# A change to a kernel

A Trainium2 kernel in Tile. Each change is traced through the code before it is run; then its result is given, and at the end why.

## The inputs

The reference program's inputs, by name, type and shape:

~~~text
x: float32 [16, 1024, 128]
adj: int32 [16, 1024, 1024]
L0_gnn_kernel_1: float32 [128, 256]
L0_gnn_bias_1: float32 [256]
L0_gnn_gamma_1: float32 [256]
L0_gnn_beta_1: float32 [256]
L0_gnn_kernel_2: float32 [256, 128]
L0_gnn_bias_2: float32 [128]
L0_gnn_gamma_2: float32 [128]
L0_gnn_beta_2: float32 [128]
L1_gnn_W: float32 [128, 128]
L1_gnn_a: float32 [256]
L2_gnn_a_0: float32 [128, 1]
L2_gnn_a_1: float32 [128, 1]
L2_gnn_a_2: float32 [128, 1]
L2_gnn_a_3: float32 [128, 1]
L3_gnn_W: float32 [128, 128]
L3_gnn_a: float32 [256, 1]
~~~

## The kernel

This version passes the check below. Parts that the changes do not touch are left out, as marked.

~~~python
from contextlib import ExitStack
import concourse.bass as bass
import concourse.tile as tile
from concourse import mybir
from concourse.masks import make_identity
from concourse._compat import with_exitstack
F32 = mybir.dt.float32
F32R = mybir.dt.float32r
BF16 = mybir.dt.bfloat16
I32 = mybir.dt.int32
U16 = mybir.dt.uint16
F16 = mybir.dt.float16
AF = mybir.ActivationFunctionType
ALU = mybir.AluOpType
AX = mybir.AxisListType
PSUM = bass.MemoryType.PSUM
P = 128
NEG = -(2.0**100)
MASKED = -(2.0**98)
LOWEST = -3.0e38
FAR = 2.0**100
OPEN = 2.0**98
# ... lines 23 to 29 stand in the diff
STEPS_APART = 9
LN_EPS = 1e-5
BN_EPS = 1e-3
@with_exitstack
def gnn_stack(ctx: ExitStack, tc: tile.TileContext, x, adj, k1, b1, g1, be1, k2, b2, g2, be2,
              w1, a1, e0, e1, e2, e3, w3, a3, out):
    nc = tc.nc
    B, N, D = x.shape
    NB = N // P
    C0 = k1.shape[1]
    CB = C0 // P
    HW = 512
    NH = N // HW
    HB = HW // P
    WX = D + 1
    WG = HW // WX
    const = ctx.enter_context(tc.tile_pool(name="const", bufs=1))
# ... lines 47 to 50 left out
    def ps_small(name):
        return ps_big(name)[:, :HW]
    ident = const.tile([P, P], F32, name="ident")
    make_identity(nc, ident)
    ident_h = const.tile([P, P], F16, name="ident_h")
    nc.vector.tensor_copy(ident_h, ident)
    ones = const.tile([P, P], F32, name="ones")
    nc.vector.memset(ones, 1.0)
    mhalf = const.tile([P, NB], F32, name="mhalf")
    nc.vector.memset(mhalf, -0.5)
    bn2 = const.tile([P, 2], F32, name="bn2")
    flag = const.tile([1, 1], I32, name="flag")
# ... lines 63 to 69 stand in the diff
        dst = pool.tile([P, P], F32, name=name)
        nc.vector.tensor_copy(dst, t[:, :P])
        return dst
    def people_weights(sp, tag=""):
        k1_sb = sp.tile([P, C0], F32, name=f"k1_sb{tag}")
        nc.scalar.dma_start(k1_sb, k1)
        k2_sb = sp.tile([P, CB, P], F32, name=f"k2_sb{tag}")
        nc.scalar.dma_start(k2_sb, k2.rearrange("(cb c) o -> c cb o", c=P))
        cols1 = sp.tile([P, 3, CB], F32, name=f"cols1{tag}")
        for n, v in enumerate((b1, g1, be1)):
            nc.scalar.dma_start(cols1[:, n, :], v.rearrange("(cb c) -> c cb", c=P))
        cols2 = sp.tile([P, 3], F32, name=f"cols2{tag}")
# ... lines 82 to 93 stand in the diff
    nc.scalar.dma_start(w3_sb, w3)
    a1_sb = sp.tile([P, 2], F32, name="a1_sb")
    nc.scalar.dma_start(a1_sb, a1.rearrange("(t o) -> o t", o=P))
    a3_sb = sp.tile([P, 2], F32, name="a3_sb")
    nc.scalar.dma_start(a3_sb, a3.rearrange("(t o) u -> o (t u)", o=P))
    edge = const.tile([P, 4], F32, name="edge")
    for n, v in enumerate((e0, e1, e2, e3)):
        nc.scalar.dma_start(edge[:, n : n + 1], v)
    edge_n = const.tile([P, 1], F32, name="edge_n")
    nc.vector.tensor_scalar_mul(edge_n, edge[:, 0:1], -1.0)
    w1t = transposed(sp, w1_sb, "w1t")
    w3t = transposed(sp, w3_sb, "w3t")
    def score_weights(w_in_out, w_out_in, a_sb, name):
# ... lines 107 to 111 left out
        cols = const.tile([P, 1], F32, name=f"{name}_c")
        nc.vector.tensor_copy(cols, t[:, 1:2])
        wide = const.tile([P, P], F32, name=f"{name}_w")
        nc.vector.tensor_scalar_mul(wide, ones, cols)
        ext_p = const.tile([P, WX + 1], F32, name=f"{name}_xp")
# ... lines 117 to 120 left out
        nc.vector.tensor_scalar_mul(wide_p, ones, ext_p[:, P + 1 : P + 2])
        sq = sp.tile([P, P], F32, name=f"{name}_sq")
        nc.vector.tensor_tensor(sq, w_in_out, w_in_out, ALU.mult)
        t = ps_small(f"{name}_norm")
        nc.tensor.matmul(t[:, :P], ones, sq, start=True, stop=True)
        norm = sp.tile([P, 1], F32, name=f"{name}_n")
        nc.vector.tensor_reduce(norm, t[:, :P], AX.X, ALU.max)
# ... lines 128 to 137 stand in the diff
        for n in range(NB):
            nc.vector.bn_stats(st[:, n, :], xs[:, n, :])
# ... lines 140 to 146 stand in the diff
        nc.vector.scalar_tensor_tensor(sh, mv[:, :, 0], -1.0, rstd, ALU.mult, ALU.mult)
        return rstd, sh
    banks.close()
    with tc.tile_pool(name="bank", bufs=2, space=PSUM) as bank, \
            tc.tile_pool(name="pair", bufs=3, space=PSUM) as pair, tc.tile_pool(name="pf", bufs=2) as pf, tc.tile_pool(name="pf_a", bufs=4 * NB) as pf_a, \
            tc.tile_pool(name="pf_t", bufs=2 * NB) as pf_t:
        def rows_of(t):
            return t.rearrange("p (k d) -> p k d", d=D)
        def ps_bank(name, dtype=F32, cols=HW):
            return bank.tile([P, cols], dtype, tag="bank", name=name)
        def in_halves(dst, src, w):
            hi, lo = dst[:, :, :w], dst[:, :, w : 2 * w]
            nc.scalar.activation(hi, src, AF.Copy, scale=1.0 / LEFT)
            nc.vector.scalar_tensor_tensor(lo, hi, -LEFT, src, ALU.mult, ALU.add)
# ... lines 161 to 163 left out
        def bring(b, res):
            res["x"] = pf.tile([P, N], F32, tag="xb", bufs=3, name=f"xb{b}")
            nc.sync.dma_start(rows_of(res["x"]), x[b].rearrange("(k p) d -> p k d", p=P))
            res["a"] = []
            for j in range(NB):
                a = pf_a.tile([P, N], F16, tag="a", name=f"a{b}_{j}")
                nc.gpsimd.dma_start(a, adj[b, j * P : (j + 1) * P, :])
                res["a"].append(a)
        def load(b, res, behind):
            xb = res["x"]
            x3 = rows_of(xb)
            with tc.issue_after(behind) if behind else ExitStack():
                rstd, sh = normed(x3, pf, f"a{b}")
# ... lines 177 to 183 stand in the diff
            res["h"] = hx
        def turned(b, res):
            deg = pf.tile([P, NB], F32, tag="deg", name=f"deg{b}")
            res["at"] = []
            for i in range(NB):
                t = ps_bank(f"at{b}_{i}", F16, N)
                for j in range(NB):
                    nc.tensor.transpose(t[:, j * P : (j + 1) * P],
                                        res["a"][j][:, i * P : (i + 1) * P], ident_h)
                at = pf_t.tile([P, N], F16, tag="at", name=f"att{b}_{i}")
                nc.scalar.activation(at, t, AF.Square, accum_out=deg[:, i : i + 1])
                res["at"].append(at)
                nc.sync.dma_start(at_far[b][i], at)
# ... lines 197 to 202 stand in the diff
                nc.tensor.matmul(acc, left[m][:, n * P : (n + 1) * P], right[:, m, :],
                                 start=(m == 0), stop=(m == NB - 1))
        def first_product(b, res):
            r = pf.tile([P, NB, D], F32, tag="r", name=f"r{b}")
            count = pf.tile([P, NB], F32, tag="count", name=f"count{b}")
            for c in range(0, NB, 2):
                t = pair.tile([P, 2, HW], F32, tag="pair", name=f"racc{b}_{c}")
                for k in range(2):
                    product(t[:, k, : 2 * D + 1], res["a"], c + k, res["h"])
                last = joined(r[:, c : c + 2], t, D)
                nc.vector.tensor_tensor(count[:, c : c + 2], res["deg"][:, c : c + 2], t[:, :, 2 * D],
                                        ALU.subtract)
            res["last"] = last
            many = pf.tile([P, NB], F32, tag="many", name=f"many{b}")
# ... lines 217 to 277 stand in the diff
    t = ps_small("odd_ps")
    nc.tensor.transpose(t[:1, :P], odd_p, ident)
# ... lines 280 to 287 stand in the diff
                nc.gpsimd.tensor_scalar_add(v, var, BN_EPS)
                rs = pn.tile([P, n], F32, name=f"{name}_r")
                nc.gpsimd.tensor_tensor(rs, v, mhalf[:, :n], ALU.pow)
                return rs
            mv1 = pn.tile([P, CB, 2], F32, name="mv1")
            for cb in range(CB):
                nc.vector.bn_aggr(mv1[:, cb, :], st1[:, cb, :, :].rearrange("p n s -> p (n s)"))
            mean1 = pn.tile([P, CB], F32, name="mean1")
            nc.vector.tensor_tensor(mean1, mv1[:, :, 0], cols1[:, 0, :], ALU.add)
            s1 = pn.tile([P, CB], F32, name="s1")
            nc.vector.tensor_tensor(s1, rstd_of(mv1[:, :, 1], CB, "bn1"), cols1[:, 1, :], ALU.mult)
            v1 = pn.tile([P, CB], F32, name="v1")
            nc.vector.tensor_tensor(v1, cols1[:, 0, :], mean1, ALU.subtract)
            nc.vector.tensor_tensor(v1, v1, s1, ALU.mult)
            nc.vector.tensor_tensor(v1, v1, cols1[:, 2, :], ALU.add)
            kc_ps, u_ps = ps_small("kc_ps"), ps_small("u_ps")
            for cb in range(CB):
                k1s = pn.tile([P, P], F32, name=f"k1s{cb}")
# ... lines 306 to 311 left out
            kc = pn.tile([P, P], F32, name="kc")
# ... lines 313 to 316 left out
            for b in range(B):
# ... lines 318 to 325 left out
                people = people_of(b, pnx)
                nc.scalar.copy(people, t)
                done(b, people)
            mv2 = pn.tile([P, 2], F32, name="mv2")
            nc.vector.bn_aggr(mv2, st2.rearrange("p n s -> p (n s)"))
            mean2 = pn.tile([P, 1], F32, name="mean2")
            nc.vector.tensor_tensor(mean2, mv2[:, 0:1], cols2[:, 0:1], ALU.add)
            nc.vector.tensor_tensor(bn2[:, 0:1], rstd_of(mv2[:, 1:2], 1, "bn2"), cols2[:, 1:2], ALU.mult)
            c2 = pn.tile([P, 1], F32, name="c2")
            nc.vector.tensor_tensor(c2, cols2[:, 0:1], mean2, ALU.subtract)
            nc.vector.tensor_tensor(c2, c2, bn2[:, 0:1], ALU.mult)
            nc.vector.tensor_tensor(bn2[:, 1:2], c2, cols2[:, 2:3], ALU.add)
    def general():
        xg = [arm.enter_context(tc.tile_pool(name=f"keep{b}", bufs=1)).tile([P, N], F32, name=f"xg{b}")
              for b in range(B)]
# ... lines 341 to 347 stand in the diff
            for n in range(NB):
                nc.vector.bn_stats(st[:, n, :], xs[:, n, :])
            for n in range(NB):
                nc.vector.bn_aggr(mv[:, n, :], st[:, n, :])
            va = pool.tile([P, NB], F32, tag="ln_va", name=f"va_{tagged}")
            nc.gpsimd.tensor_scalar_add(va, mv[:, :, 1], LN_EPS)
            rstd = pool.tile([P, NB], F32, tag="ln_rs", name=f"rs_{tagged}")
            nc.gpsimd.tensor_tensor(rstd, va, mhalf, ALU.pow)
            sh = pool.tile([P, NB], F32, tag="ln_sh", name=f"sh_{tagged}")
            nc.vector.scalar_tensor_tensor(sh, mv[:, :, 0], -1.0, rstd, ALU.mult, ALU.mult)
            h = pool.tile([P, NB, D], F32, tag="h", bufs=h_bufs, name=f"h_{tagged}")
            for n in range(NB):
                nc.scalar.activation(h[:, n, :], xs[:, n, :], AF.Relu,
                                     bias=sh[:, n : n + 1], scale=rstd[:, n : n + 1])
            return h
        qt = sp.tile([NB, B, P], F32, name="qt")
        with tc.tile_pool(name="pa", bufs=2) as pa, tc.tile_pool(name="pa_rows", bufs=10) as rows:
            def load(b):
                xb = pa.tile([P, NB, D], F32, tag="xb", name=f"xb{b}")
# ... lines 367 to 369 left out
                    a = rows.tile([P, N], I32, tag="adj", name=f"adj{b}_{j}")
# ... lines 371 to 380 left out
            for b in range(B):
# ... lines 382 to 424 left out
                for cb in range(CB):
                    for hf in range(NH):
# ... lines 427 to 429 left out
                        nc.vector.bn_stats(st1[:, cb, b * NH + hf, :], t)
                gacc = ps_big(f"gacc{b}")
                for i in range(NB):
                    for hf in range(NH):
                        nc.tensor.matmul(gacc[:, hf * HW : (hf + 1) * HW], r[:, i, :],
                                         wt[i][:, hf * HW : (hf + 1) * HW],
                                         start=(i == 0), stop=(i == NB - 1))
                nc.scalar.copy(xg[b], gacc)
                t = ps_small(f"qt{b}")
                nc.tensor.transpose(t[:NB, :P], q, ident)
                nc.vector.tensor_copy(qt[:, b, :], t[:NB, :P])
        def spread_q(b, u, pool):
            qx = pool.tile([NB, NB, P], F32, tag="qx", name=f"qx{b}")
# ... lines 443 to 449 stand in the diff
        code_p = arm.enter_context(tc.tile_pool(name="code", bufs=2 * NB))
        def attend(b, layer, values, score, finish):
            sums = pb.tile([P, NB], F32, tag="sums", name=f"sums{b}_{layer}")
            tops = pb.tile([P, NB], F32, tag="tops", name=f"tops{b}_{layer}")
            pts = {}
            def turn(n, p):
                hf, k = divmod(n, HB)
                if k == 0:
                    pts[hf] = pb.tile([P, NB, HW], F32, tag="pt", name=f"pt{b}_{layer}_{hf}")
                t = ps_big(f"ptp{b}_{layer}_{n}")
                for m in range(NB):
                    nc.tensor.transpose(t[:, m * P : (m + 1) * P], p[:, m * P : (m + 1) * P], ident)
                nc.scalar.copy(pts[hf][:, :, k * P : (k + 1) * P], t.rearrange("p (m n) -> p m n", n=P))
            def gather(hf):
                acc = ps_small(f"acc{b}_{layer}_{hf}")
                for m in range(NB):
                    nc.tensor.matmul(acc, values[:, m, :], pts[hf][:, m, :],
                                     start=(m == 0), stop=(m == NB - 1))
                ot = pb.tile([P, HW], F32, tag="ot", name=f"ot{b}_{layer}_{hf}")
                nc.scalar.copy(ot, acc)
                t = ps_small(f"on{b}_{layer}_{hf}")
                for k in range(HB):
                    nc.tensor.transpose(t[:, k * P : (k + 1) * P], ot[:, k * P : (k + 1) * P], ident)
                sl = slice(hf * HB, (hf + 1) * HB)
                rc = pb.tile([P, HB], F32, tag="rc", name=f"rc{b}_{layer}_{hf}")
                nc.vector.reciprocal(rc, sums[:, sl])
                finish(hf, t.rearrange("p (k d) -> p k d", d=D), rc, tops[:, sl])
            last = None
            for n in range(NB + 1):
# ... lines 479 to 485 left out
                last = (n, p)
# ... lines 487 to 505 left out
        def gat(b, layer, xs, codes, weights, masked, finish):
# ... lines 507 to 510 left out
            src = pb.tile([P, NB], F32, tag="src", name=f"src{b}_{layer}")
# ... lines 512 to 528 left out
            dst = pb.tile([P, N], F32, tag="ht", bufs=3, name=f"dst{b}_{layer}")
# ... lines 530 to 541 left out
        def add_people(b):
            xb = rows.tile([P, N], F32, tag="z", bufs=4, name=f"xc{b}")
# ... lines 544 to 550 left out
        def layers(b):
            add_people(b)
            xs = xg[b].rearrange("p (k d) -> p k d", d=D)
# ... lines 554 to 556 left out
                    a = rows.tile([P, N], I32, tag="adj", name=f"ad{b}_{n}")
# ... lines 558 to 571 left out
            def score2(n, top, tagged):
                c = codes(n)
                hk = pb.tile([P, 4, P], F32, tag="hk", name=f"hk{tagged}")
                for k in range(4):
                    nc.scalar.activation(hk[:, k, :], ht[:, n * P : (n + 1) * P], AF.Copy,
                                         scale=edge[:, k : k + 1])
# ... lines 578 to 602 left out
            def finish3(hf, o, rc, top):
# ... lines 604 to 609 left out
                xh = xs[:, hf * HB : (hf + 1) * HB, :]
                nc.vector.scalar_tensor_tensor(m, m, -1.0, xh, ALU.add, ALU.add)
                nc.vector.scalar_tensor_tensor(xh, y, 0.0, m, ALU.max, ALU.add)
                nc.sync.dma_start(
                    out[b, hf * HW : (hf + 1) * HW, :].rearrange("(k p) d -> p k d", p=P), xh)
            yield from gat(b, 3, xs, codes, gat3, ALU.is_le, finish3)
        behind = 6
        running, b = [], 0
        while running or b < B:
            if b < B and len(running) < 2 and (not running or running[0][1] > behind):
                running.append([layers(b), 0])
                b += 1
            for r in list(running):
# ... lines 623 to 650 stand in the diff
    HW = 512
    NH = N // HW
    HB = HW // P
    WX = D + 1
    WS = D + 2
    WG = HW // WS
    with ExitStack() as ctx:
        big = ctx.enter_context(tc.tile_pool(name="big_p", bufs=3, space=PSUM))
        small = ctx.enter_context(tc.tile_pool(name="small_p", bufs=2, space=PSUM))
        pc = ctx.enter_context(tc.tile_pool(name="pc", bufs=2))
        wide_at = pc.tile([1, 2 * B], F32, bufs=1, name="wide_at")
# ... lines 662 to 668 left out
        def ps_small(name):
            return small.tile([P, HW], F32, tag="small", name=name)
# ... lines 671 to 674 left out
        def norm(b, layer, xs, res):
            tg = f"{b}_{layer}"
            st = pc.tile([P, NB, 6], F32, tag="ln_st", bufs=3, name=f"st{tg}")
            mv = pc.tile([P, NB, 2], F32, tag="ln_mv", bufs=3, name=f"mv{tg}")
# ... lines 679 to 682 left out
            va = pc.tile([P, NB], F32, tag="ln_va", name=f"va{tg}")
# ... lines 684 to 690 left out
            for n in range(NB):
                nc.scalar.activation(h[:, n, :], xs[:, n, :], AF.Relu,
                                     bias=sh[:, n : n + 1], scale=rstd[:, n : n + 1])
# ... lines 694 to 701 left out
        def gat(b, layer, xs, weights, finish):
            w, wsrc = weights
            tg = f"{b}_{layer}"
            res = {}
            yield from norm(b, layer, xs, res)
            ht = res["ht"]
            wx = pc.tile([P, NB, WS], F32, tag="wx", name=f"wx{tg}")
# ... lines 709 to 720 left out
            tj = pc.tile([P, NB], F32, tag="tj", name=f"tj{tg}")
# ... lines 722 to 727 left out
            sr = pc.tile([P, N], F32, tag="sr", bufs=2, name=f"sr{tg}")
# ... lines 729 to 745 left out
            uv = pc.tile([P, 2, NB], F32, tag="uv", name=f"uv{tg}")
            nc.scalar.activation(uv[:, 0, :], nt, AF.Exp, bias=top[:, 0:1], scale=-1.0)
            nc.scalar.activation(uv[:, 1, :], nt, AF.Exp, bias=slope_top, scale=-SLOPE)
            nc.vector.tensor_scalar_mul(uv, uv, LEFT * LEFT)
            z = pc.tile([P, NB], F32, tag="z", name=f"z{tg}")
            nc.vector.tensor_scalar(z, s, top[:, 0:1], None, ALU.subtract)
            zl = pc.tile([P, NB], F32, tag="zl", name=f"zl{tg}")
            nc.vector.scalar_tensor_tensor(zl, z, SLOPE, z, ALU.mult, ALU.max)
            row = pc.tile([P, 2, NB], F32, tag="row", name=f"row{tg}")
            nc.vector.tensor_tensor(row[:, 0, :], z, zl, ALU.subtract)
            nc.vector.scalar_tensor_tensor(row[:, 1, :], z, SLOPE, zl, ALU.mult, ALU.subtract)
            nc.scalar.activation(row, row, AF.Exp)
# ... lines 758 to 782 stand in the diff
                nc.vector.scalar_tensor_tensor(px[:, :, WX:], px[:, :, :WX], -LEFT, f, ALU.mult, ALU.add)
                pieces.append(px)
                yield
            def products(hf):
                yy = y_tile(f"yy{tg}_{hf}")[:, : HB * 2 * WX].rearrange("p (k c) -> p k c", c=2 * WX)
                for k in range(HB):
                    i = hf * HB + k
                    t = ps_big(f"av{tg}_{i}").rearrange("p (n c) -> p n c", c=HW)
                    for n in range(2):
                        for j in range(NB):
                            nc.tensor.matmul(t[:, n, : 2 * WX], parts[hf][n][j][:, k * P : (k + 1) * P], pieces[n][:, j, :],
                                             start=(j == 0), stop=(j == NB - 1))
                    nc.scalar.mul(yy[:, k, :], t[:, 0, : 2 * WX], row[:, 0, i : i + 1])
# ... lines 796 to 809 left out
        def attend(b, layer, values, score, finish):
# ... lines 811 to 813 left out
            def turn(n, p):
                hf, k = divmod(n, HB)
                if k == 0:
                    pts[hf] = pc.tile([P, NB, HW], F32, tag="pt", bufs=1, name=f"pt{b}_{layer}_{hf}")
                t = ps_big(f"ptp{b}_{layer}_{n}")
                for m in range(NB):
                    nc.tensor.transpose(t[:, m * P : (m + 1) * P], p[:, m * P : (m + 1) * P], ident)
                nc.scalar.copy(pts[hf][:, :, k * P : (k + 1) * P], t.rearrange("p (m n) -> p m n", n=P))
            def gather(hf):
                acc = ps_small(f"acc{b}_{layer}_{hf}")
                for m in range(NB):
                    nc.tensor.matmul(acc, values[:, m, :], pts[hf][:, m, :],
                                     start=(m == 0), stop=(m == NB - 1))
                ot = pc.tile([P, HW], F32, tag="ot", bufs=2, name=f"ot{b}_{layer}_{hf}")
                nc.scalar.copy(ot, acc)
                t = ps_small(f"on{b}_{layer}_{hf}")
                for k in range(HB):
                    nc.tensor.transpose(t[:, k * P : (k + 1) * P], ot[:, k * P : (k + 1) * P], ident)
                sl = slice(hf * HB, (hf + 1) * HB)
# ... lines 833 to 863 stand in the diff
                for k in range(HB):
                    n = hf * HB + k
                    nc.vector.scalar_tensor_tensor(xs[:, n, :], o[:, k, :D], rc[:, k : k + 1],
                                                   xs[:, n, :], ALU.mult, ALU.add)
            yield from gat(b, 1, xs, gat1, added)
            res = {}
            yield from norm(b, 2, xs, res)
            h, ht = res["h"], res["ht"]
            hk = pc.tile([P, N], F32, tag="ht", bufs=5, name=f"hk{b}")
# ... lines 873 to 882 stand in the diff
                                     ht[:, hf * HW : (hf + 1) * HW], start=True, stop=True)
                y = y_tile(f"z{tagged}")[:, :N]
                nc.vector.tensor_tensor_reduce(y, t, mask, 1.0, HIGHEST, ALU.add, ALU.min, accum_out=low)
                nc.vector.scalar_tensor_tensor(y, y, SLOPE, y, ALU.mult, ALU.min)
                nm = pc.tile([P, 1], F32, tag="nm", bufs=8, name=f"nm{tagged}")
                nc.vector.scalar_tensor_tensor(nm, low, SLOPE, low, ALU.mult, ALU.min)
                return y, nm
            yield from attend(b, 2, h, score2, added)
            def finish3(hf, o, rc):
                y = pc.tile([P, HB, D], F32, tag="ot", bufs=2, name=f"y{b}_{hf}")
                for k in range(HB):
                    nc.vector.tensor_scalar_mul(y[:, k, :], o[:, k, :D], rc[:, k : k + 1])
                m = pc.tile([P, HB, D], F32, tag="ot", bufs=2, name=f"m{b}_{hf}")
                nc.vector.tensor_scalar_min(m, y, 0.0)
                nc.scalar.activation(m, m, AF.Exp)
                xh = xs[:, hf * HB : (hf + 1) * HB, :]
                nc.vector.scalar_tensor_tensor(m, m, -1.0, xh, ALU.add, ALU.add)
                nc.vector.scalar_tensor_tensor(xh, y, 0.0, m, ALU.max, ALU.add)
                nc.sync.dma_start(
                    out[b, hf * HW : (hf + 1) * HW, :].rearrange("(k p) d -> p k d", p=P), xh)
# ... lines 903 to 909 stand in the diff
                r[1] += 1
                if next(r[0], r) is r:
                    running.remove(r)
        wide = pc.tile([1, 1], F32, bufs=1, name="wide")
        nc.vector.tensor_reduce(wide, wide_at, AX.X, ALU.max)
        nc.vector.tensor_copy(flag, wide)
_INS = ['x', 'adj', 'L0_gnn_kernel_1', 'L0_gnn_bias_1', 'L0_gnn_gamma_1', 'L0_gnn_beta_1',
        'L0_gnn_kernel_2', 'L0_gnn_bias_2', 'L0_gnn_gamma_2', 'L0_gnn_beta_2', 'L1_gnn_W', 'L1_gnn_a',
        'L2_gnn_a_0', 'L2_gnn_a_1', 'L2_gnn_a_2', 'L2_gnn_a_3', 'L3_gnn_W', 'L3_gnn_a']
def kernel(**inputs):
# ... lines 920 to 926 left out
    for name in _INS:
        a = _np.ascontiguousarray(inputs[name])
        arrays[f"in_{name}_dram"] = a
        args.append(nc.dram_tensor(f"in_{name}_dram", a.shape, _mybir.dt.from_np(a.dtype), kind="ExternalInput").ap())
    shape = inputs['x'].shape
    args.append(nc.dram_tensor("out_0_dram", shape, _mybir.dt.float32, kind="ExternalOutput").ap())
# ... lines 933 to 936 left out
~~~

## The check

Each version is built for the chip and then run in the instruction-level simulator with its race detector on. The run must end, and the outputs must be finite and agree with the reference within bounds. A version can fail by a data race, a semaphore race, a deadlock, NaN or inf, wrong values, a read of memory that it has not written, or a refusal by the build. The simulator fills memory that was never written with NaN and refuses most reads of bytes that still belong to an earlier tile. Tile gives a tile its slot at its first write; tiles of one tag take their slots in the order in which the code first writes them, while other ready work may be reordered; a deadlock over slots is found when the kernel is built.

## Change 1, to the kernel above

~~~diff
--- before.py
+++ after.py
@@ -23,7 +23,6 @@
 HIGHEST = 3.0e38
 SLOPE = 0.2
 LEFT = 2.0**11
-UP = 2.0**10
 MOST = 31.0
 WIDEST = 10.0
 STREAMS = 4
@@ -63,7 +62,10 @@
     far = ctx.enter_context(tc.tile_pool(name="far", bufs=1, space=bass.MemoryType.DRAM))
     g_far = [far.tile([P, N], F32, name=f"g_far{b}") for b in range(B)]
     at_far = [far.tile([NB, P, N], F16, name=f"at_far{b}") for b in range(B)]
-    people_far = [far.tile([P, N], F32, name=f"people_far{b}") for b in range(B)]
+    plain = ExitStack()
+    kept = plain.enter_context(tc.tile_pool(name="kept", bufs=1))
+    q_keep = kept.tile([P, B, NB], F32, name="q_keep")
+    people = [kept.tile([P, P], F32, name=f"people{n}") for n in range(3)]
     def transposed(pool, src, name):
         t = ps_small(f"{name}_ps")
         nc.tensor.transpose(t[:, :P], src, ident)
@@ -82,12 +84,10 @@
         for n, v in enumerate((b2, g2, be2)):
             nc.scalar.dma_start(cols2[:, n : n + 1], v.rearrange("(c o) -> c o", o=1))
         k1t = [transposed(sp, k1_sb[:, cb * P : (cb + 1) * P], f"k1t{cb}{tag}") for cb in range(CB)]
-        st1 = sp.tile([P, CB, B * NH, 6], F32, name=f"st1{tag}")
-        return k1_sb, k2_sb, k1t, cols1, cols2, st1
+        return k1_sb, k2_sb, k1t, cols1, cols2
     stat = ExitStack()
     sp = stat.enter_context(tc.tile_pool(name="stat", bufs=1))
     first = people_weights(sp)
-    k1_sb, st1 = first[0], first[5]
     w1_sb = sp.tile([P, P], F32, name="w1_sb")
     nc.scalar.dma_start(w1_sb, w1)
     w3_sb = sp.tile([P, P], F32, name="w3_sb")
@@ -128,10 +128,14 @@
         return (ext, wide), (ext_p, wide_p), norm
     gat1, gat1_p, norm1 = score_weights(w1t, w1_sb, a1_sb, "gat1")
     gat3, gat3_p, norm3 = score_weights(w3_sb, w3t, a3_sb, "gat3")
-    q_all = sp.tile([B, N], F32, name="q_all")
-    odd = sp.tile([P, 2 * B * NB + 2], F32, name="odd")
+    odd = sp.tile([P, 3 * B * NB + 2], F32, name="odd")
     for n, norm in enumerate((norm1, norm3)):
-        nc.vector.tensor_scalar(odd[:, 2 * B * NB + n : 2 * B * NB + n + 1], norm, MOST**2 / D, None, ALU.is_gt)
+        nc.vector.tensor_scalar(odd[:, 3 * B * NB + n : 3 * B * NB + n + 1], norm, MOST**2 / D, None, ALU.is_gt)
+    gram_r = sp.tile([P, 2 * D + 2], F32, name="gram_r")
+    gram_g = sp.tile([P, 2 * D + 5], F32, name="gram_g")
+    for t in (gram_r, gram_g):
+        nc.gpsimd.memset(t, 0.0)
+    centre = sp.tile([P, D], F32, name="centre")
     def normed(xs, pool, tagged):
         st = pool.tile([P, NB, 6], F32, tag="ln_st", name=f"st_{tagged}")
         mv = pool.tile([P, NB, 2], F32, tag="ln_mv", name=f"mv_{tagged}")
@@ -140,7 +144,7 @@
         for n in range(NB):
             nc.vector.bn_aggr(mv[:, n, :], st[:, n, :])
         va = pool.tile([P, NB], F32, tag="ln_va", name=f"va_{tagged}")
-        nc.gpsimd.tensor_scalar_add(va, mv[:, :, 1], LN_EPS)
+        nc.gpsimd.tensor_scalar(va, mv[:, :, 1], LN_EPS, LEFT**-2, ALU.add, ALU.mult)
         rstd = pool.tile([P, NB], F32, tag="ln_rs", name=f"rs_{tagged}")
         nc.gpsimd.tensor_tensor(rstd, va, mhalf, ALU.pow)
         sh = pool.tile([P, NB], F32, tag="ln_sh", name=f"sh_{tagged}")
@@ -177,7 +181,14 @@
             for n in range(NB):
                 nc.scalar.activation(x3[:, n, :], x3[:, n, :], AF.Identity, bias=sh[:, n : n + 1],
                                      scale=rstd[:, n : n + 1])
-            nc.vector.tensor_scalar(xb, xb, 0.0, LEFT, ALU.max, ALU.mult)
+            if b == 0:
+                nc.vector.tensor_scalar_max(xb, xb, 0.0)
+                t = ps_bank("centre_ps")
+                for n in range(NB):
+                    nc.tensor.matmul(t[:, :D], ones, x3[:, n, :], start=(n == 0), stop=(n == NB - 1))
+                nc.scalar.activation(centre, t[:, :D], AF.Copy, scale=1.0 / N)
+            nc.vector.scalar_tensor_tensor(x3, x3, 0.0, centre.unsqueeze(1).to_broadcast([P, NB, D]),
+                                           ALU.max, ALU.subtract)
             hx = pf.tile([P, NB, 2 * D + 1], F16, tag="hx", name=f"hx{b}")
             in_halves(hx, x3, D)
             nc.gpsimd.memset(hx[:, :, 2 * D :], 1.0)
@@ -197,6 +208,9 @@
             rdeg = pf.tile([P, NB], F32, tag="rdeg", name=f"rdeg{b}")
             nc.vector.tensor_scalar_max(rdeg, deg, 0.5)
             nc.vector.reciprocal(rdeg, rdeg)
+            nc.vector.tensor_scalar_mul(rdeg, rdeg, LEFT)
+            o = (2 * B + b) * NB
+            nc.vector.tensor_scalar(odd[:, o : o + NB], deg, 0.5, None, ALU.is_lt)
             res["deg"], res["rdeg"] = deg, rdeg
         def product(acc, left, n, right):
             for m in range(NB):
@@ -217,61 +231,74 @@
             nc.vector.tensor_scalar(many, res["deg"], N + 0.5, None, ALU.is_gt)
             nc.vector.scalar_tensor_tensor(odd[:, b * NB : (b + 1) * NB], count, 0.5, many, ALU.is_gt, ALU.max)
             nc.vector.tensor_tensor(r, r, res["rdeg"].unsqueeze(2).to_broadcast([P, NB, D]), ALU.mult)
-            res["r"] = r
+            rr = pf.tile([P, NB, WX], F32, tag="rr", bufs=1, name=f"rr{b}")
             rd = pf.tile([P, NB], F32, tag="rd", name=f"rd{b}")
-            nc.vector.tensor_scalar_mul(rd, res["rdeg"], LEFT * UP)
-            rr = pf.tile([P, NB, WX], F32, tag="rr", bufs=1, name=f"rr{b}")
+            nc.vector.tensor_scalar_mul(rd, res["rdeg"], LEFT)
             nc.vector.tensor_tensor(rr[:, :, :D], r, rd.unsqueeze(2).to_broadcast([P, NB, D]), ALU.mult)
-            nc.vector.tensor_copy(rr[:, :, D], rd)
+            nc.vector.tensor_scalar_mul(rr[:, :, D], rd, LEFT)
             rx = pf.tile([P, NB, 2 * WX], F16, tag="rx", name=f"rx{b}")
             in_halves(rx, rr, WX)
             res["rx"] = rx
-        def rows_turned(dst, src, name, scale=1.0):
+            rh = pf.tile([P, NB, 2 * D + 1], F16, tag="rh", name=f"rh{b}")
+            in_halves(rh, r, D)
+            nc.gpsimd.memset(rh[:, :, 2 * D :], 1.0)
+            res["rh"] = rh
+        def sums_of_products(total, xh, own, name):
+            w, d = xh.shape[2], D
+            t = ps_bank(name)
+            for k in range(NB):
+                nc.tensor.matmul(t[:, :w], xh[:, k, :d], xh[:, k, :], start=(k == 0), stop=(k == NB - 1))
+            for k in range(NB):
+                nc.tensor.matmul(t[:, w : w + own], xh[:, k, d : 2 * d], xh[:, k, w - own :],
+                                 start=(k == 0), stop=(k == NB - 1))
+            nc.vector.tensor_tensor(total, total, t[:, : w + own], ALU.add)
+        def rows_turned(dst, src, name, scale):
             for hf in range(NH):
                 t = ps_bank(f"{name}_{hf}")
                 for k in range(HB):
                     nc.tensor.transpose(t[:, k * P : (k + 1) * P], src[:, hf * HB + k, :D], ident)
                 nc.scalar.activation(dst[:, hf * HW : (hf + 1) * HW], t, AF.Copy, scale=scale)
         def second_products(b, res):
-            rs = pf.tile([P, N], F32, tag="rs", name=f"rs{b}")
-            rows_turned(rs, res["r"], f"rn{b}")
             g = pf.tile([P, NB, WX], F32, tag="g", name=f"g{b}")
             for i in range(0, NB, 2):
                 t = pair.tile([P, 2, HW], F32, tag="pair", name=f"gacc{b}_{i}")
                 for k in range(2):
                     product(t[:, k, : 2 * WX], res["at"], i + k, res["rx"])
                 joined(g[:, i : i + 2], t, WX)
-            for cb in range(CB):
-                for hf in range(NH):
-                    t = ps_bank(f"reg{b}_{cb}_{hf}")
-                    nc.tensor.matmul(t, k1_sb[:, cb * P : (cb + 1) * P],
-                                     rs[:, hf * HW : (hf + 1) * HW], start=True, stop=True)
-                    nc.vector.bn_stats(st1[:, cb, b * NH + hf, :], t)
+            sums_of_products(gram_r, res["rh"], 1, f"gram_r{b}")
             o = (B + b) * NB
             nc.vector.tensor_scalar(odd[:, o : o + NB], g[:, :, D], 0.5, None, ALU.is_lt)
+            nc.vector.tensor_scalar_mul(q_keep[:, b, :], g[:, :, D], 1.0 / LEFT)
             gt = pf.tile([P, N], F32, tag="gt", name=f"gt{b}")
-            rows_turned(gt, g, f"gt{b}", 1.0 / UP)
+            rows_turned(gt, g, f"gt{b}", 1.0 / LEFT)
             nc.scalar.dma_start(g_far[b], gt)
-            t = ps_bank(f"qt{b}")
-            nc.tensor.transpose(t[:NB, :P], g[:, :, D], ident)
-            qt = pf.tile([NB, P], F32, tag="qt", name=f"qt{b}")
-            nc.scalar.activation(qt, t[:NB, :P], AF.Copy, scale=1.0 / UP)
-            nc.scalar.dma_start(q_all[b : b + 1, :].rearrange("o (k c) -> o k c", c=P), qt)
+            gh = pf.tile([P, NB, 2 * D + 3], F16, tag="gh", name=f"gh{b}")
+            in_halves(gh, g[:, :, :D], D)
+            nc.vector.tensor_copy(gh[:, :, 2 * D + 1], q_keep[:, b, :])
+            nc.vector.scalar_tensor_tensor(gh[:, :, 2 * D], gh[:, :, 2 * D + 1], -LEFT, g[:, :, D],
+                                           ALU.mult, ALU.add)
+            nc.gpsimd.memset(gh[:, :, 2 * D + 2 :], 1.0)
+            res["gh"] = gh
+        def people_products(b, res):
+            sums_of_products(gram_g, res["gh"], 2, f"gram_g{b}")
         state = [{} for _ in range(B)]
         for b in range(2):
             bring(b, state[b])
         load(0, state[0], None)
-        for b in range(B + 1):
+        for b in range(B + 2):
             if b + 2 < B:
                 bring(b + 2, state[b + 2])
             if b < B:
                 turned(b, state[b])
+            if b > 1:
+                people_products(b - 2, state[b - 2])
+                state[b - 2].clear()
+            if b < B:
                 first_product(b, state[b])
             if b + 1 < B:
                 load(b + 1, state[b + 1], state[b]["last"])
-            if b:
+            if 0 < b <= B:
                 second_products(b - 1, state[b - 1])
-                state[b - 1].clear()
     big[0] = banks.enter_context(tc.tile_pool(name="big", bufs=4, space=PSUM))
     odd_p = sp.tile([P, 1], F32, name="odd_p")
     nc.vector.tensor_reduce(odd_p, odd, AX.X, ALU.max)
@@ -280,8 +307,104 @@
     odd_1 = sp.tile([1, 1], F32, name="odd_1")
     nc.vector.tensor_reduce(odd_1, t[:1, :P], AX.X, ALU.max)
     nc.vector.tensor_copy(flag, odd_1)
-    def second(weights, spread, fetch, people_of, done):
-        k1_sb, k2_sb, k1t, cols1, cols2, st1 = weights
+    def norms():
+        k1_sb, k2_sb, k1t, cols1, cols2 = first
+        rows = float(B * N)
+        with tc.tile_pool(name="pm", bufs=1) as pm:
+            def tile_of(n, name):
+                return pm.tile([P, n], F32, name=name)
+            def products_of(total, name):
+                t = ps_small(f"{name}_ps")
+                nc.tensor.transpose(t[:, :D], total[:, D : 2 * D], ident)
+                c = tile_of(D, name)
+                nc.vector.tensor_tensor(c, t[:, :D], total[:, D : 2 * D], ALU.add)
+                nc.vector.scalar_tensor_tensor(c, c, 1.0 / LEFT, total[:, :D], ALU.mult, ALU.add)
+                return c
+            def joined_sum(total, hi, lo, name):
+                v = tile_of(1, name)
+                nc.vector.scalar_tensor_tensor(v, total[:, lo : lo + 1], 1.0 / LEFT, total[:, hi : hi + 1],
+                                               ALU.mult, ALU.add)
+                return v
+            def scale_of(sq, mean, n, gamma, name):
+                v = tile_of(n, f"{name}_v")
+                nc.vector.tensor_tensor(v, mean, mean, ALU.mult)
+                nc.vector.tensor_tensor(v, sq, v, ALU.subtract)
+                nc.vector.tensor_scalar_max(v, v, 0.0)
+                nc.gpsimd.tensor_scalar_add(v, v, BN_EPS)
+                nc.gpsimd.tensor_tensor(v, v, mhalf[:, :n], ALU.pow)
+                nc.vector.tensor_tensor(v, v, gamma, ALU.mult)
+                return v
+            c_r, c_g = products_of(gram_r, "c_r"), products_of(gram_g, "c_g")
+            m_r = joined_sum(gram_r, 2 * D, 2 * D + 1, "m_r")
+            m_g = joined_sum(gram_g, 2 * D + 2, 2 * D + 4, "m_g")
+            gq = tile_of(1, "gq")
+            nc.vector.tensor_tensor(gq, gram_g[:, 2 * D : 2 * D + 1], gram_g[:, 2 * D + 3 : 2 * D + 4], ALU.add)
+            nc.vector.scalar_tensor_tensor(gq, gq, 1.0 / LEFT, gram_g[:, 2 * D + 1 : 2 * D + 2], ALU.mult, ALU.add)
+            qs = tile_of(2, "qs")
+            sq = tile_of(B * NB, "sq")
+            nc.scalar.activation(sq, q_keep.rearrange("p b n -> p (b n)"), AF.Square, accum_out=qs[:, 1:2])
+            nc.vector.tensor_reduce(qs[:, 0:1], q_keep.rearrange("p b n -> p (b n)"), AX.X, ALU.add)
+            t = ps_small("kr_ps")
+            nc.tensor.matmul(t[:, :C0], c_r, k1_sb, start=True, stop=True)
+            kr = tile_of(C0, "kr")
+            nc.vector.tensor_tensor(kr, t[:, :C0], k1_sb, ALU.mult)
+            t = ps_small("mom_ps")
+            for cb in range(CB):
+                nc.tensor.matmul(t[:, cb : cb + 1], kr[:, cb * P : (cb + 1) * P], ones[:, :1], start=True, stop=True)
+                nc.tensor.matmul(t[:, CB + cb : CB + cb + 1], k1_sb[:, cb * P : (cb + 1) * P], m_r, start=True, stop=True)
+            nc.tensor.matmul(t[:, 2 * CB : 2 * CB + 2], ones, qs, start=True, stop=True)
+            mom = tile_of(2 * CB + 2, "mom")
+            nc.vector.tensor_scalar_mul(mom, t[:, : 2 * CB + 2], 1.0 / rows)
+            s1 = scale_of(mom[:, :CB], mom[:, CB : 2 * CB], CB, cols1[:, 1, :], "s1")
+            mean1 = tile_of(CB, "mean1")
+            nc.vector.tensor_tensor(mean1, mom[:, CB : 2 * CB], cols1[:, 0, :], ALU.add)
+            v1 = tile_of(CB, "v1")
+            nc.vector.tensor_tensor(v1, cols1[:, 0, :], mean1, ALU.subtract)
+            nc.vector.tensor_tensor(v1, v1, s1, ALU.mult)
+            nc.vector.tensor_tensor(v1, v1, cols1[:, 2, :], ALU.add)
+            t, tu = ps_small("kc_ps"), ps_small("u_ps")
+            for cb in range(CB):
+                k1s = tile_of(P, f"k1s{cb}")
+                nc.vector.tensor_scalar_mul(k1s, k1t[cb], s1[:, cb : cb + 1])
+                nc.tensor.matmul(t[:, :P], k1s, k2_sb[:, cb, :], start=(cb == 0), stop=(cb == CB - 1))
+                nc.tensor.matmul(tu[:, :1], k2_sb[:, cb, :], v1[:, cb : cb + 1], start=(cb == 0), stop=(cb == CB - 1))
+            kc = tile_of(P, "kc")
+            nc.vector.tensor_copy(kc, t[:, :P])
+            u = tile_of(1, "u")
+            nc.vector.tensor_copy(u, tu[:, :1])
+            t = ps_small("kg_ps")
+            nc.tensor.matmul(t[:, :P], c_g, kc, start=True, stop=True)
+            kg = tile_of(P, "kg")
+            nc.vector.tensor_tensor(kg, t[:, :P], kc, ALU.mult)
+            t = ps_small("mom2_ps")
+            nc.tensor.matmul(t[:, 0:1], kg, ones[:, :1], start=True, stop=True)
+            nc.tensor.matmul(t[:, 1:2], kc, gq, start=True, stop=True)
+            nc.tensor.matmul(t[:, 2:3], kc, m_g, start=True, stop=True)
+            mom2 = tile_of(3, "mom2")
+            nc.vector.tensor_scalar_mul(mom2, t[:, :3], 1.0 / rows)
+            mean = tile_of(1, "mean")
+            nc.vector.scalar_tensor_tensor(mean, u, mom[:, 2 * CB : 2 * CB + 1], mom2[:, 2:3], ALU.mult, ALU.add)
+            sq2 = tile_of(1, "sq2")
+            nc.vector.tensor_scalar(sq2, u, mom[:, 2 * CB + 1 : 2 * CB + 2], None, ALU.mult)
+            nc.vector.scalar_tensor_tensor(sq2, mom2[:, 1:2], 2.0, sq2, ALU.mult, ALU.add)
+            nc.vector.scalar_tensor_tensor(sq2, sq2, u, mom2[:, 0:1], ALU.mult, ALU.add)
+            cols = tile_of(3, "cols")
+            nc.vector.tensor_copy(cols[:, 0:1], scale_of(sq2, mean, 1, cols2[:, 1:2], "s2"))
+            nc.vector.tensor_tensor(cols[:, 1:2], u, cols[:, 0:1], ALU.mult)
+            mean2 = tile_of(1, "mean2")
+            nc.vector.tensor_tensor(mean2, mean, cols2[:, 0:1], ALU.add)
+            nc.vector.tensor_tensor(mean2, cols2[:, 0:1], mean2, ALU.subtract)
+            nc.vector.scalar_tensor_tensor(cols[:, 2:3], mean2, cols[:, 0:1], cols2[:, 2:3], ALU.mult, ALU.add)
+            diag = pm.tile([P, 3, P], F32, name="diag")
+            for n in range(3):
+                nc.vector.tensor_scalar_mul(diag[:, n, :], ident, cols[:, n : n + 1])
+            t = ps_small("rows_ps")
+            nc.tensor.matmul(t[:, : 3 * P], ones, diag.rearrange("p n c -> p (n c)"), start=True, stop=True)
+            nc.vector.tensor_tensor(people[0], kc, t[:, :P], ALU.mult)
+            for n in range(1, 3):
+                nc.vector.tensor_copy(people[n], t[:, n * P : (n + 1) * P])
+    def second(weights, st1, spread, fetch, people_of, done):
+        k1_sb, k2_sb, k1t, cols1, cols2 = weights
         with tc.tile_pool(name="pn", bufs=1) as pn, tc.tile_pool(name="pn_x", bufs=3) as pnx:
             def rstd_of(var, n, name):
                 v = pn.tile([P, n], F32, name=f"{name}_v")
@@ -341,7 +464,8 @@
         stat = ExitStack()
         sp = stat.enter_context(tc.tile_pool(name="stat_g", bufs=1))
         weights = people_weights(sp, "_g")
-        k1_sb, st1 = weights[0], weights[5]
+        k1_sb = weights[0]
+        st1 = sp.tile([P, CB, B * NH, 6], F32, name="st1")
         def norm_relu(xs, pool, tagged, h_bufs=2):
             st = pool.tile([P, NB, 6], F32, tag="ln_st", name=f"st_{tagged}")
             mv = pool.tile([P, NB, 2], F32, tag="ln_mv", name=f"mv_{tagged}")
@@ -443,7 +567,7 @@
             nc.vector.tensor_tensor(qx, qt[:, b : b + 1, :].to_broadcast([NB, NB, P]),
                                     ident[:NB, :NB].unsqueeze(2).to_broadcast([NB, NB, P]), ALU.mult)
             return u[:NB, :], lambda hf: qx[:, hf * HB : (hf + 1) * HB, :].rearrange("q n p -> q (n p)")
-        second(weights, spread_q, lambda b, pool: xg[b], lambda b, pool: xg[b], lambda b, people: None)
+        second(weights, st1, spread_q, lambda b, pool: xg[b], lambda b, pool: xg[b], lambda b, people: None)
         stat.close()
         pb = arm.enter_context(tc.tile_pool(name="pb", bufs=2))
         rows = arm.enter_context(tc.tile_pool(name="pb_rows", bufs=2))
@@ -623,28 +747,17 @@
                 r[1] += 1
                 if next(r[0], r) is r:
                     running.remove(r)
-    def spread_pair(b, u, pool):
-        ub = pool.tile([B, P], F32, tag="ub", name=f"ub{b}")
-        nc.vector.tensor_scalar_mul(ub, u[:B], ident[:B, b : b + 1])
-        return ub, lambda hf: q_all[:, hf * HW : (hf + 1) * HW]
-    def fetch(b, pool):
-        g = pool.tile([P, N], F32, tag="g", name=f"gf{b}")
-        nc.sync.dma_start(g, g_far[b])
-        return g
-    def people_of(b, pool):
-        return pool.tile([P, N], F32, tag="people", name=f"people{b}")
-    def done(b, people):
-        nc.scalar.dma_start(people_far[b], people)
-    second(first, spread_pair, fetch, people_of, done)
+    norms()
     stat.close()
     banks.close()
     with tc.If(nc.values_load(flag[:1, :1], min_val=0, max_val=1) == 0):
-        plain_layers(tc, people_far, at_far, x, adj, out, ident, mhalf, bn2, edge_n, gat1_p, gat3_p, flag)
+        plain_layers(tc, g_far, q_keep, people, at_far, x, adj, out, ident, mhalf, edge_n, gat1_p, gat3_p, flag)
+    plain.close()
     with tc.If(nc.values_load(flag[:1, :1], min_val=0, max_val=1) == 1):
         with ExitStack() as arm:
             big[0] = arm.enter_context(tc.tile_pool(name="big_g", bufs=4, space=PSUM))
             general()
-def plain_layers(tc, people_far, at_far, x, adj, out, ident, mhalf, bn2, edge_n, gat1, gat3, flag):
+def plain_layers(tc, g_far, q_keep, people, at_far, x, adj, out, ident, mhalf, edge_n, gat1, gat3, flag):
     nc = tc.nc
     B, N, D = x.shape
     NB = N // P
@@ -758,25 +871,30 @@
             yield
             def split(hf):
                 cols = slice(hf * HW, (hf + 1) * HW)
-                for j in range(NB):
-                    down = pc.tile([P, HW], F16, tag=f"down{b % STREAMS}", bufs=NB, name=f"down{tg}_{hf}_{j}")
-                    nc.sync.dma_start(down, at_far[b][j][:, cols])
-                    sign = pc.tile([P, HW], U16, tag=f"up{b % STREAMS}", bufs=NB, name=f"up{tg}_{hf}_{j}")
-                    nc.scalar.activation(sign, sr[:, cols], AF.Sign, bias=tj[:, j : j + 1])
+                for j in range(0, NB, 2):
+                    down = pc.tile([P, 2, HW], F16, tag=f"down{b % STREAMS}", bufs=NB // 2, name=f"down{tg}_{hf}_{j}")
+                    nc.sync.dma_start(down, at_far[b][j : j + 2, :, cols].rearrange("k p i -> p k i"))
+                    sign = pc.tile([P, 2, HW], U16, tag=f"up{b % STREAMS}", bufs=NB // 2, name=f"up{tg}_{hf}_{j}")
+                    for k in range(2):
+                        nc.scalar.activation(sign[:, k, :], sr[:, cols], AF.Sign, bias=tj[:, j + k : j + k + 1])
                     up = sign.bitcast(F16)
                     nc.vector.tensor_tensor(up, sign, down, ALU.mult)
                     nc.vector.tensor_tensor(down, down, up, ALU.subtract)
-                    parts[hf][0].append(up)
-                    parts[hf][1].append(down)
-                    if j % 2:
-                        yield
+                    for k in range(2):
+                        parts[hf][0].append(up[:, k, :])
+                        parts[hf][1].append(down[:, k, :])
+                    yield
             parts = [[[], []] for _ in range(NH)]
             yield from split(0)
             pieces = []
             for n in range(2):
                 f = y_tile(f"f{tg}_{n}")[:, : NB * WX].rearrange("p (k c) -> p k c", c=WX)
-                for k in range(NB):
-                    nc.scalar.mul(f[:, k, :D], wx[:, k, :D], uv[:, n, k : k + 1])
+                if 2 > n:
+                    for k in range(NB):
+                        nc.scalar.mul(f[:, k, :D], wx[:, k, :D], uv[:, n, k : k + 1])
+                else:
+                    nc.vector.tensor_tensor(f[:, :, :D], wx[:, :, :D],
+                                            uv[:, n, :].unsqueeze(2).to_broadcast([P, NB, D]), ALU.mult)
                 nc.vector.tensor_copy(f[:, :, D], uv[:, n, :])
                 px = pc.tile([P, NB, 2 * WX], F16, tag="px", bufs=4, name=f"px{tg}_{n}")
                 nc.scalar.activation(px[:, :, :WX], f, AF.Copy, scale=1.0 / LEFT)
@@ -833,31 +951,34 @@
                 rc = pc.tile([P, HB], F32, tag="rc", name=f"rc{b}_{layer}_{hf}")
                 nc.vector.reciprocal(rc, sums[:, sl])
                 finish(hf, rows_of(t), rc)
-            last = None
-            for n in range(NB + 1):
+            ready = []
+            for n in range(NB + 2):
                 if n < NB:
                     y, low = score(n, lows[:, n : n + 1], f"{b}_{layer}_{n}")
                     nc.scalar.activation(y, y, AF.Exp, bias=low, scale=-1.0,
                                          accum_out=sums[:, n : n + 1])
-                if n > 1 and (n - 1) % HB == 0:
-                    gather((n - 1) // HB - 1)
-                if last is not None:
-                    turn(*last)
-                last = (n, y)
+                    ready.append((n, y))
+                if n >= 2:
+                    turn(*ready.pop(0))
+                    if (n - 2) % HB == HB - 1 and n < NB + 2 - 1:
+                        gather((n - 2) // HB)
                 yield
             gather(NH - 1)
             yield
         def layers(b):
+            kc, u, c = people
             xg = pc.tile([P, N], F32, tag="xg", bufs=STREAMS, name=f"xg{b}")
             xs = rows_of(xg)
             nc.sync.dma_start(xs, x[b].rearrange("(k p) d -> p k d", p=P))
-            pp = pc.tile([P, N], F32, tag="pp", bufs=1, name=f"pp{b}")
-            nc.sync.dma_start(pp, people_far[b])
-            nc.vector.tensor_scalar(pp, pp, bn2[:, 0:1], bn2[:, 1:2], ALU.mult, ALU.add)
+            gt = pc.tile([P, N], F32, tag="gt", bufs=1, name=f"gt{b}")
+            nc.sync.dma_start(gt, g_far[b])
+            for n in range(NB):
+                nc.vector.scalar_tensor_tensor(xs[:, n, :], u, q_keep[:, b, n : n + 1], xs[:, n, :], ALU.mult, ALU.add)
+            nc.gpsimd.tensor_tensor(xs, xs, c.unsqueeze(1).to_broadcast([P, NB, D]), ALU.add)
             yield
             t = ps_big(f"x1_{b}")
             for n in range(NB):
-                nc.tensor.transpose(t[:, n * P : (n + 1) * P], pp[:, n * P : (n + 1) * P], ident)
+                nc.tensor.matmul(t[:, n * P : (n + 1) * P], gt[:, n * P : (n + 1) * P], kc, start=True, stop=True)
             nc.vector.tensor_tensor(xg, t, xg, ALU.add)
             yield
             def added(hf, o, rc):
@@ -873,10 +994,9 @@
             nc.vector.tensor_scalar_mul(hk, ht, edge_n)
             yield
             def score2(n, low, tagged):
-                a = pc.tile([P, N], BF16, tag="adj", bufs=2, name=f"ad{tagged}")
-                nc.gpsimd.dma_start(a, adj[b, n * P : (n + 1) * P, :])
-                mask = pc.tile([P, N], BF16, tag="mask", bufs=3, name=f"mask{tagged}")
-                nc.vector.tensor_scalar(mask, a, 0.0, FAR, ALU.is_equal, ALU.mult)
+                mask = pc.tile([P, N], BF16, tag="mask", bufs=4, name=f"mask{tagged}")
+                nc.gpsimd.dma_start(mask, adj[b, n * P : (n + 1) * P, :])
+                nc.vector.tensor_scalar(mask, mask, 0.0, FAR, ALU.is_equal, ALU.mult)
                 t = ps_big(f"ek{tagged}")
                 for hf in range(NH):
                     nc.tensor.matmul(t[:, hf * HW : (hf + 1) * HW], hk[:, n * P : (n + 1) * P],
@@ -903,7 +1023,7 @@
             yield from gat(b, 3, xs, gat3, finish3)
         running, b = [], 0
         while running or b < B:
-            if b < B and len(running) < STREAMS and (not running or running[-1][1] > STEPS_APART):
+            if b < B and len(running) < STREAMS and (not running or running[-1][1] > 9):
                 running.append([layers(b), 0])
                 b += 1
             for r in list(running):
~~~

### Trace

1. The diff in order.
 - Constants: `UP` is removed.
 - Setup: `people_far` goes. Pool `kept` arrives with `q_keep` [P,B,NB] and three `people` [P,P] tiles. `people_weights` loses `st1`.
 - Stat pool: `odd` widens to 3·B·NB+2. `gram_r` [P,258], `gram_g` [P,261] and `centre` are new for D=128.
 - `normed`: `va` gets a factor LEFT**-2.
 - `load`: PSUM tile `centre_ps` on tag "bank", and a subtraction of `centre`.
 - `turned`: `rdeg` is multiplied by LEFT, plus a third `odd` block.
 - `first_product`: `rd`, `rr`, `rh` change.
 - New: `sums_of_products`, `gh`, `people_products`. The loop runs to B+2.
 - `norms()` replaces the plain arm's `second`, and `general` makes its own `st1`.
 - `plain_layers`: paired `down`/`sign` tiles, `f`, a `ready` queue in `attend`, people by matmul, in-place `mask`, a literal 9.

2. Centring. `va = (var + LN_EPS) * LEFT**-2`, and power -0.5 gives LEFT·rstd, so `sh` carries LEFT too. After Identity, x3 is LEFT·norm. For b=0, `ones` × x3 over 8 row blocks accumulates in columns 0..127 of one bank, n=0 with start and the last with stop. With scale 1/N, `centre` is LEFT·mean. Batches above 0 read `centre` written in load(0), and the STT does max then subtract. A constant shift of h leaves mean aggregation shifted by that constant wherever deg>0. Rows with deg 0 set the new `odd` block at offset (2B+b)·NB, which ends at 3·B·NB, just below the norm flags. BN1 removes the shift. Consistent.

3. Units of the split. `in_halves` writes hi = src/LEFT and lo = src − LEFT·hi, so src must be LEFT·v for hi = v. The body of `joined` is left out. Its unit k follows from the old printed lines: old rr[:, :, D] = LEFT·UP/deg, hi = UP/deg, and the result was scaled 1/UP to give q, which meets u as a natural factor. So k = 1, and `joined` returns the sum of src/LEFT. The old data column agrees: natural r × LEFT·UP/deg, later 1/UP.

4. First product, new units. `joined` gives Σa·(h−c), natural. `rdeg` is max(deg,0.5), then reciprocal, then `tensor_scalar_mul(rdeg, rdeg, LEFT)`, so LEFT/deg. `r = r * rdeg` = LEFT·mean. `in_halves(rh, r, D)` then has natural hi, and gram_r is in natural units.

5. Second product: which power of LEFT is in `rr`? `tensor_scalar_mul(rd, res["rdeg"], LEFT)` reads the already scaled tile, so rd = LEFT²/deg. `rr[:, :, :D] = r*rd` = LEFT·mean·LEFT²/deg = LEFT³·mean/deg. Column D is rd·LEFT = LEFT³/deg. Hi in fp16 is then LEFT²·mean/deg and LEFT²/deg, and g after `joined` is LEFT²·g_true and LEFT²·q. The readers divide by one LEFT only: `q_keep = g[:, :, D] * 1/LEFT`, `rows_turned(gt, g, ..., 1.0 / LEFT)`, and `gh` hi = g/LEFT. All three hold 2048 times the true value. UP was 2**10 and divided out exactly; here one factor of LEFT stays.

6. Does a later step cancel it? In `norms`, kc and u come from gram_r and are natural. `c_g` is LEFT² times true; gq, whose two factors both carry LEFT, is LEFT² too; m_g is LEFT times. `qs` holds LEFT·Σq and LEFT²·Σq². So `mean` is LEFT·true and `sq2` is LEFT²·true, and the variance is LEFT²·var = 4194304·var. `scale_of` adds plain BN_EPS = 1e-3. The scale is thus gamma/(LEFT·sqrt(var + 1e-3/4194304)). Multiplied by LEFT·g and LEFT·q, the factor cancels in the product, but epsilon has effectively vanished: the output is larger than the reference by sqrt((var+1e-3)/var).

7. Size of that error. g is an average of averages over deg neighbours. For a dense 0/1 adjacency with N near 1024, deg is about 512, and the variance of a doubly averaged value is far below 1, plausibly near or below 1e-3. At var = 1e-3 the ratio is 1.41; at 1e-4 it is 3.3. `people` then enters x in the plain arm, so the outputs shift visibly. Only var ≫ 1e-3 would hide this. The layer-norm hunk adds its epsilon before scaling; this one has no counterpart.

8. Can fp16 overflow instead? Hi of column D is 4194304/deg. It exceeds 65504 when deg < 64.03. At deg 512 it is 8192, finite. For sparse graphs hi would be inf, lo −inf, and a zero adjacency entry times inf gives NaN. `q_keep` near 2048 fits, and so does `gh`. The input density is not printed, so this route is possible only.

9. Gram products. w=257 or 259; own=1 or 2; total 258 or 261, matching the tiles and within 512 columns. The second group's start clears the bank's bits (the Trainium skill, PSUM, says bits, not data), but the first group has finished, and w.. is disjoint. Columns of `gh`: 256 q lo, 257 q hi, 258 ones. gq takes 256, 259 and 257; m_g takes 258 and 260. Correct indices. Only one PSUM operand appears in each vector add. In `kc_ps`/`u_ps` the interleaved groups lie in separate tiles.

10. Loop. people_products(b−2) at trip b reads `gh` from second_products(b−2) run at trip b−1; last trip b=B+1 reads state B−1. `0 < b <= B` covers all B. `clear()` follows the last reader.

11. `attend`. For NB=8, trip n=2 turns 0, trip n=5 turns 3 and gathers half 0, trip n=6 turns 4 and takes `pts[1]` from the single "pt" slot after gather(0)'s reads. Trip 9 turns 7; its gather comes after the loop. The slot order holds. `ready` keeps y alive for two trips; the bufs of `y_tile` are left out.

12. Paired `down`: bufs NB//2 with two blocks each keeps the same bytes, and both halves of `sign` are written before the multiply. `2 > n` is always true, so `f` is unchanged. In-place `mask` has the cast DMA issued from gpsimd, the queue allowed to cast. `kept` closes after the first If, its last reader.

13. Weighing. No build or ordering fault shows in the printed lines. The surplus LEFT in `rd` is certain on every schedule. With dense degrees it stays finite and shrinks BN2's epsilon by 4194304, forecasting finite wrong values. NaN from fp16 overflow is second, should degrees fall below 65.

Verdict before the run: it gives wrong values (chance of passing: 12 in 100).

### Result

The version produced NaN or inf.

~~~text
NonfiniteError: rx0_522 has 5743 nonfinite elements, 4.347595687984496%
~~~

## Trying a fix

Steps 5 and 8 found this. The 5743 elements at 4.3476% imply 132096 elements, P·NB·WX, so one half of `rx` for batch 0: `hi` overflows fp16. `rd` must equal the already scaled `rdeg`, LEFT/deg; this spares `rh` and every reader dividing by one LEFT.

~~~diff
--- before.py
+++ after.py
@@ -233,6 +233,5 @@
             nc.vector.tensor_tensor(r, r, res["rdeg"].unsqueeze(2).to_broadcast([P, NB, D]), ALU.mult)
             rr = pf.tile([P, NB, WX], F32, tag="rr", bufs=1, name=f"rr{b}")
-            rd = pf.tile([P, NB], F32, tag="rd", name=f"rd{b}")
-            nc.vector.tensor_scalar_mul(rd, res["rdeg"], LEFT)
+            rd = res["rdeg"]
             nc.vector.tensor_tensor(rr[:, :, :D], r, rd.unsqueeze(2).to_broadcast([P, NB, D]), ALU.mult)
             nc.vector.tensor_scalar_mul(rr[:, :, D], rd, LEFT)
~~~

Column D of `rr` becomes LEFT²/deg, so its `hi` is LEFT/deg, at most 4096 even at the clamp of 0.5. `g` then carries one LEFT, which `q_keep`, `gt` and `gh` divide out, and BN_EPS again meets a natural variance. The patch removes one small tile and adds none; `rdeg` is read slightly longer within the same batch. What remains is a fault in later code that the early stop hid, perhaps in `norms` or `attend`, whose printed arithmetic and order agree. Chance of passing: 87 in 100.

The patched version passed the check.

The pass confirms that the surplus LEFT was the fault and that no second fault stood behind it in this check; the patched version was not run on a chip. The patch cures: it changes the values, adds no order and gives up no part of the change. One LEFT per reader is what `q_keep`, `gt` and `gh` divide out, and no other printed place needs mending. That `joined` adds no factor of its own is inferred, since its body is left out; the overflow of column D does not rest on it. No hunk was tested alone.

## Why change 1 failed

The rule that decides the case is the code's arithmetic set against fp16's range: in `in_halves` the upper half is the source divided by LEFT and must not exceed 65504 in size. Before the change `rdeg` was 1/deg and `rd` LEFT·UP/deg, so column D of that half was UP/deg, at most 2048 at the floor of 0.5.

The data columns overflow as well, where |mean|/deg exceeds about 1/64. In one half, column D has only 1024 entries, fewer than the elements reported.

A chip would be harmed (not run): the surplus factor sits in the operands, whatever the checker says.

The trace in hindsight. Steps 5 and 8 reached the right line and the overflow, but steps 7 and 13 ranked them wrongly. The size of the reported operand fits N = 1024, but the degree "about 512" in step 7 came from nothing printed, and step 13 built the order on it. Step 7 also calls g an average of averages, but `rr` holds mean/deg and the second product sums it, so the weights of a row add up to q, which need not be 1.

The code shows that low degrees are meant to stay on this path: `rdeg` is floored at 0.5, and the new check `tensor_scalar(odd[:, o : o + NB], deg, 0.5, None, ALU.is_lt)` flags only rows below 0.5. For a 0/1 adjacency, every degree from 1 to 64 therefore overflows column D. The overflow also comes in `first_product`, well before `norms` can use a weakened epsilon.

Step 8 looked only at column D and missed the data columns. The shrunk epsilon of step 6 has the same surplus factor as its cause, and the patched version does not have it.

To carry over. When a change moves a power-of-two scale into a shared tile such as `rdeg`, recount the scale at every reader and compare each fp16 operand with 65504 at the smallest degree that the code's own guards admit, before judging errors further down.
